# A change to a kernel

A Trainium2 kernel in raw Bass. Each change is traced through the code before it is run; then its result is given, and at the end why.

## The inputs

From the reference program:

~~~python
kernel_name = 'mk_adaln_d2_jaxref_r8_e52c53'
~~~

The reference program's inputs, by name, type and shape:

~~~text
L0_attn_hidden_states: float32 [2, 1024, 256]
L0_attn_W_qkvz: float32 [256, 12288]
L0_attn_W_ba: float32 [256, 64]
L0_attn_conv_w: float32 [8192, 4]
L0_attn_dt_bias: float32 [32]
L0_attn_A_log: float32 [32]
L0_attn_norm_weight: float32 [128]
L0_attn_W_out: float32 [4096, 256]
L0_ffn_W_up: float32 [256, 256]
L0_ffn_W_down: float32 [256, 256]
L0_ffn_W_gate: float32 [8, 256]
L0_ffn_W_expert: float32 [256, 256]
L0_c: float32 [2, 256]
L0_wmod: float32 [256, 1536]
L1_attn_Wq: float32 [256, 256]
L1_attn_bq: float32 [256]
L1_attn_Wk: float32 [256, 64]
L1_attn_bk: float32 [64]
L1_attn_Wv: float32 [256, 64]
L1_attn_bv: float32 [64]
L1_attn_Wo: float32 [256, 256]
L1_attn_bo: float32 [256]
L1_ffn_gate_w: float32 [256, 8]
L1_ffn_w_gate: float32 [8, 256, 176]
L1_ffn_w_up: float32 [8, 256, 176]
L1_ffn_w_down: float32 [8, 176, 256]
L1_c: float32 [2, 256]
L1_wmod: float32 [256, 1536]
~~~

## The kernel

This version passes the check below. Parts that the changes do not touch are left out, as marked.

~~~python
from contextlib import ExitStack
import numpy as np
import concourse.bass as bass
from concourse import mybir
F32 = mybir.dt.float32
BF16 = mybir.dt.bfloat16
I32 = mybir.dt.int32
U32 = mybir.dt.uint32
ALU = mybir.AluOpType
ACT = mybir.ActivationFunctionType
AX = mybir.AxisListType
P = 128
DIM = 256
KT = DIM // P
B = 2
T = 1024
CH = T // P
HK = 16
RATIO = 2
STEPS = HK * CH
M = B * RATIO
LEVELS = 7
# ... lines 23 to 124 left out
def ln_phase(nc, A, sh, sem):
    with ExitStack() as ctx:
# ... lines 127 to 147 left out
        ident = sh.masks[:, 0:P]
# ... lines 149 to 277 left out
def delta_phase(nc, A, sh, sem):
    with ExitStack() as ctx:
# ... lines 280 to 284 left out
        w_out = sb("w_out", [P, 2, RATIO * DIM])
        norm_w = sb("norm_w_sb", [P, 1])
        h_in = [sb(f"h_in{p}", [P, KT, B, P]) for p in range(2)]
        gate = [sb(f"gate_in{p}", [P, 6, B, RATIO]) for p in range(2)]
# ... lines 289 to 291 left out
        squares = sb("squares", [P, 2, B, P])
# ... lines 293 to 296 left out
        qs_scale = [sb(f"qs_scale{p}", [P, B, RATIO]) for p in range(2)]
        g_below = sb("g_below", [P, M, P])
        decay = sb("decay", [P, M, P])
        kkq = sb("kkq", [P, 2, B, P])
        m_neg = [sb(f"m_neg{p}", [P, M, P]) for p in range(2)]
        a_t = [sb(f"a_t{p}", [P, B, RATIO, P]) for p in range(2)]
        z_neg = [sb(f"z_neg{l}", [P, M * P]) for l in range(LEVELS)]
# ... lines 304 to 312 left out
        qs = sb("qs", [P, M, P])
        state = sb("state", [P, B, RATIO, P])
        o = sb("o", [P, M, P])
        z_tanh = sb("z_tanh", [P, M * P])
        z_silu = [sb(f"z_silu{p}", [P, M * P]) for p in range(2)]
        gated = sb("gated", [P, M * P])
# ... lines 319 to 321 left out
        scaled = sb("scaled", [P, M, P])
        o_t = sb("o_t", [P, M, P])
        bank = [ctx.enter_context(nc.psum_tensor(f"bank{k}", [P, 512], F32)) for k in range(8)]
        y = sh.y
        ident = sh.masks[:, 0:P]
        below = sh.masks[:, 3 * P + P:5 * P]
        upto = sh.masks[:, 3 * P:4 * P]
        kkq_mask = sh.masks[:, P:3 * P].rearrange("p (a n) -> p a n", a=2)
        ones = sh.masks[:, 5 * P:5 * P + 1]
        ld_const, ld_wqkv, ld_wz, ld_wout = (sem(n) for n in ("ld_const", "ld_wqkv", "ld_wz", "ld_wout"))
        ld_h, ld_taps, ld_gate = ([sem(f"{n}{p}") for p in range(2)] for n in ("ld_h", "ld_taps", "ld_gate"))
        (pe_proj, pe_z, pe_kkq, pe_dd, pe_v, pe_k, pe_dt, pe_lev_e, pe_lev_l, pe_inv_e, pe_inv_l, pe_ks, pe_qs, pe_u,
         pe_s, pe_o, pe_xt, pe_y) = (
            sem("pe_" + n) for n in ("proj", "z", "kkq", "dd", "v", "k", "dt", "lev_e", "lev_l", "inv_e", "inv_l", "ks",
                                     "qs", "u", "s", "o", "xt", "y"))
        act_raw, act_conv, act_dec, act_k, act_t_e, act_t_l, act_r_e, act_r_l, act_u, act_z, act_xt = (
            sem("act_" + n) for n in ("raw", "conv", "dec", "k", "t_e", "t_l", "r_e", "r_l", "u", "z", "xt"))
        (dve_conv, dve_qkv, dve_kkq, dve_m, dve_v, dve_a, dve_z_e, dve_z_l, dve_rhs, dve_qs, dve_s, dve_o, dve_zs,
         dve_red, dve_y, dve_init) = (
            sem("dve_" + n) for n in ("conv", "qkv", "kkq", "m", "v", "a", "z_e", "z_l", "rhs", "qs", "s", "o", "zs",
                                      "red", "y", "init"))
        (pl_sq, pl_rn, pl_sc, pl_g, pl_r, pl_kd, pl_gt, pl_gsq, pl_on, pl_x) = (
            sem(n) for n in ("pl_sq", "pl_rn", "pl_sc", "pl_g", "pl_r", "pl_kd", "pl_gt", "pl_gsq", "pl_on", "pl_x"))
# ... lines 345 to 356 left out
        def _(sp):
            sp.dma_start(norm_w[:], A["norm_w"]).then_inc(ld_const, 16)
            def chunk(step, kh, c, p, first):
                if not first:
                    sp.wait_ge(pe_z, step - 1)
                sp.dma_start(h_in[p][:], sh.h[:, :, bass.ds(c * (B * P), B * P)].rearrange("p k (b t) -> p k b t", b=B)).then_inc(ld_h[p], 16)
                if not first:
                    sp.wait_ge(dve_conv, (step - 1) * 16)
                sp.dma_start(taps[p][:].rearrange("p a b -> p (a b)"), A["conv_w"][:, bass.ds(kh * 16, 16)]).then_inc(ld_taps[p], 16)
                if not first:
                    sp.wait_ge(dve_s, step - 1)
                    sp.wait_ge(pl_kd, step - 1)
                sp.dma_start(gate[p][:].rearrange("p q b r -> p (q b r)"),
                             sh.gates[:, bass.ds(step, 1)].rearrange("p s q m -> p (s q m)")).then_inc(ld_gate[p], 16)
            def weights(kh, first):
                src = A["L0_attn_W_qkvz"].rearrange("(k p) n -> p k n", p=P)
                if not first:
                    sp.wait_ge(pe_proj, 4 * CH * kh)
                sp.dma_start(w_qkv[:], src[:, :, bass.ds(kh * WCOL, QKV)]).then_inc(ld_wqkv, 16)
            def weights_z(kh, first):
                src = A["L0_attn_W_qkvz"].rearrange("(k p) n -> p k n", p=P)
                if not first:
                    sp.wait_ge(pe_z, CH * kh)
                sp.dma_start(w_z[:], src[:, :, bass.ds(kh * WCOL + QKV, RATIO * P)]).then_inc(ld_wz, 16)
            def weights_out(kh, first):
                src = A["L0_attn_W_out"].rearrange("(h r e) n -> e h r n", e=P, r=RATIO)
                if not first:
                    sp.wait_ge(pe_y, CH * (kh - 1))
                sp.dma_start(w_out[:, bass.ds(kh % 2, 1)].rearrange("p a (r n) -> p (a r) n", r=RATIO),
                             src[:, bass.ds(kh, 1)].rearrange("p a r n -> p (a r) n")).then_inc(ld_wout, 16)
# ... lines 387 to 400 left out
        EARLY, LATE = 4, LEVELS - 4
        cols = lambda m: slice(m * P, (m + 1) * P)
        @block.tensor
        def _(pe):
            def project(i, p, ct):
                j = ct // 2
                if ct == 0:
                    pe.wait_ge(ld_h[p], 16 * (i // 2 + 1))
                    pe.wait_ge(ld_wqkv, weights_count(i))
                out = bank[j][:, (ct % 2) * B * P:(ct % 2 + 1) * B * P]
                for k in range(KT):
                    mm = pe.matmul(out, w_qkv[:, k, ct * P:(ct + 1) * P], h_in[p][:, k].rearrange("p b t -> p (b t)"),
                                   start=(k == 0), stop=(k == KT - 1))
                mm.then_inc(pe_proj, 1)
            def weights_count(i):
                return 16 * (i // CH + 1)
            def body(i, p, nxt, cur, prev, prev2):
                q = 1 - p
                def level(l, n, done):
                    src = z_neg[0] if l == 1 else r_inv[n]
                    for m in range(M):
                        mm = pe.matmul(bank[6][:, m * 64:(m + 1) * 64], m_neg[n][:, m, :],
                                       half(src[:, cols(m)], l, True), start=True, stop=True)
                    mm.then_inc(done, 1)
                def grow(l, n, done):
                    for m in range(M):
                        mm = pe.matmul(bank[7][:, m * 64:(m + 1) * 64], t_inv[n][:, cols(m)],
                                       half(z_neg[l][:, cols(m)], l, True), start=True, stop=True)
                    if l < LEVELS - 1:
                        for m in range(M):
                            mm = pe.matmul(bank[7][:, 256 + m * 64:256 + (m + 1) * 64], z_neg[l][:, cols(m)],
                                           half(t_inv[n][:, cols(m)], l, False), start=True, stop=True)
                    mm.then_inc(done, 1)
                def level_early(l):
                    pe.wait_ge(dve_z_e, EARLY * i + l)
                    if l > 1:
# ... lines 437 to 451 stand in the diff
                    k = l - EARLY
                    if k == 0:
                        pe.wait_ge(act_r_e, (EARLY - 1) * i)
# ... lines 455 to 462 stand in the diff
                    pe.wait_ge(dve_z_l, LATE * (i - 1) + k + 1)
                    if k == 0:
                        pe.wait_ge(act_t_e, EARLY * i)
                        if cur:
# ... lines 467 to 474 stand in the diff
                if not prev and not prev2:
# ... lines 476 to 508 stand in the diff
                        pe.wait_ge(act_raw, 2 * i + 1)
                    for b in range(B):
                        mm = pe.matmul(bank[0][:, b * 256:(b + 1) * 256], kt(q, b), state[:, b].rearrange("p r e -> p (r e)"),
                                       start=True, stop=True)
                    mm.then_inc(pe_ks, 1)
                    if cur:
                        pe.wait_ge(act_raw, 2 * i + 2)
                    for b in range(B):
# ... lines 517 to 601 stand in the diff
                        pe.wait_ge(dve_v, i + 1)
                    else:
                        pe.wait_ge(dve_y, i - 1)
# ... lines 605 to 621 stand in the diff
                        pe.wait_ge(act_k, i + 1)
                    for m in range(M):
# ... lines 624 to 640 stand in the diff
            def raw_copy(i, j):
                act.wait_ge(pe_proj, 4 * i + 2 * j + 2)
                c = i % CH
                for a in range(2):
                    mm = act.activation(raw[:, 2 * j + a, :, bass.ds(c * P + 3, P)],
                                        bank[j][:, a * 256:(a + 1) * 256].rearrange("p (b t) -> p b t", b=B), ACT.Copy)
                mm.then_inc(act_raw, 1)
            def conv_tanh(i, p, j):
                act.wait_ge(dve_conv, 16 * i + 8 * j + 8)
                act.activation(qkv[p][:, 2 * j:2 * j + 2].rearrange("p a b t -> p (a b t)"),
                               conv[:, 2 * j:2 * j + 2].rearrange("p a b t -> p (a b t)"), ACT.Tanh, scale=0.5).then_inc(act_conv, 1)
            def inverse(l, n, r_done, t_done):
                act.activation(half(r_inv[n][:], l, True), bank[7][:, 0:256].rearrange("p (q s) -> p q s", s=1 << l),
                               ACT.Copy).then_inc(r_done, 1)
                if l < LEVELS - 1:
                    act.activation(half(t_inv[n][:], l, False), bank[7][:, 256:512].rearrange("p (q s) -> p q s", s=1 << l),
                                   ACT.Copy).then_inc(t_done, 1)
            def body(i, p, nxt, cur, prev, prev2):
                q = 1 - p
                def early(l):
                    act.wait_ge(pe_inv_e, EARLY * i + l + 1)
                    inverse(l, p, act_r_e, act_t_e)
                def late(l):
                    act.wait_ge(pe_inv_l, LATE * (i - 1) + l - EARLY + 1)
                    inverse(l, q, act_r_l, act_t_l)
                if not prev and not prev2:
                    act.wait_ge(ld_const, 16)
# ... lines 668 to 696 stand in the diff
                    raw_copy(i + 1, 0)
                if prev:
# ... lines 699 to 712 stand in the diff
            def convolve(i, p, j, taps_now):
                c = i % CH
                if 0 in taps_now:
                    dve.wait_ge(act_raw, 2 * i + j + 1)
                    if j == 0:
                        dve.wait_ge(ld_taps[p], 16 * (i // 2 + 1))
                for tap in taps_now:
                    for a in range(2):
                        n = 8 * j + 2 * tap + a
                        src = raw[:, 2 * j + a, :, bass.ds(c * P + tap, P)]
                        dst = conv[:, 2 * j + a]
                        w = taps[p][:, 2 * j + a, tap:tap + 1]
                        if tap == 0:
                            dve.tensor_scalar(dst, src, w, None, ALU.mult).then_inc(dve_conv, 1)
                        else:
                            dve.wait_ge(dve_conv, 16 * i + n - 1)
                            dve.scalar_tensor_tensor(dst, src, w, dst, ALU.mult, ALU.add).then_inc(dve_conv, 1)
            def conv_silu(i, p, j):
                dve.wait_ge(act_conv, 2 * i + j + 1)
                f = lambda t: t[:, 2 * j:2 * j + 2].rearrange("p a b t -> p (a b t)")
                dve.scalar_tensor_tensor(f(qkv[p]), f(qkv[p]), 1.0, f(conv), ALU.add, ALU.mult).then_inc(dve_qkv, 1)
            def join(l, produced, count, done):
                wait_apart(dve, sh, produced, count)
                src = half(bank[6][:], 0, True) if l == 0 else bank[6][:, 0:256].rearrange("p (q s) -> p q s", s=1 << l)
                dve.copy_predicated(half(z_neg[l][:], l, True), sh.level_masks[:, l].rearrange("p (q s) -> p q s", s=1 << l),
                                    src).then_inc(done, 1)
            def body(i, p, nxt, cur, prev, prev2):
                q = 1 - p
                def join_early(l):
                    join(l, pe_lev_e, EARLY * i + l + 1, dve_z_e)
                def join_late(l):
                    join(l, pe_lev_l, LATE * (i - 1) + l - EARLY + 1, dve_z_l)
                if not prev and not prev2:
                    dve.memset(raw[:, :, :, 0:3], 0.0)
                    dve.memset(state[:], 0.0)
                    for l in range(LEVELS):
                        dve.tensor_copy(z_neg[l][:].rearrange("p (m n) -> p m n", m=M), ident.unsqueeze(1).to_broadcast([P, M, P]))
                    dve.wait_ge(ld_const, 16)
# ... lines 751 to 766 stand in the diff
                    for m in range(M):
                        mm = dve.scalar_tensor_tensor(rhs[:, m, :], bank[0][:, cols(m)],
# ... lines 769 to 775 stand in the diff
                    for m in range(M):
                        mm = dve.scalar_tensor_tensor(m_neg[p][:, m, :], decay[:, m, :], beta_r2[p][:, m // RATIO, m % RATIO:m % RATIO + 1],
                                                      kkq[:, 0, m // RATIO, :], ALU.mult, ALU.mult)
                    mm.then_inc(dve_m, 1)
                    dve.wait_ge(pe_dt, i + 1)
                    dve.tensor_tensor(a_t[p][:], bank[5][:].rearrange("p (b r t) -> p b r t", b=B, r=RATIO),
# ... lines 782 to 811 stand in the diff
                if cur:
                    join_early(3)
                if prev:
                    dve.wait_ge(pe_s, i)
                    for m in range(M):
                        b, r = m // RATIO, m % RATIO
# ... lines 818 to 828 stand in the diff
                        mm = dve.scalar_tensor_tensor(o[:, b * RATIO:(b + 1) * RATIO, :], bank[5][:, b * 256:(b + 1) * 256].rearrange("p (r e) -> p r e", r=RATIO),
# ... lines 830 to 854 stand in the diff
                    pool.tensor_tensor(rnorm[p][:].rearrange("p a b -> p (a b)"), norms,
                                       sh.pw[:, 2:3].to_broadcast([P, 4]), ALU.add).then_inc(pl_rn, 1)
                    pool.wait_ge(pl_rn, 2 * i + 1)
                    pool.tensor_tensor(rnorm[p][:].rearrange("p a b -> p (a b)"), rnorm[p][:].rearrange("p a b -> p (a b)"),
                                       sh.pw[:, 0:1].to_broadcast([P, 4]), ALU.pow).then_inc(pl_rn, 1)
                    pool.wait_ge(pl_rn, 2 * i + 2)
                    rk = rnorm[p][:, 1].unsqueeze(2).to_broadcast([P, B, RATIO])
                    rq = rnorm[p][:, 0].unsqueeze(2).to_broadcast([P, B, RATIO])
                    pool.tensor_tensor(beta_r[p][:], gate[p][:, 0], rk, ALU.mult).then_inc(pl_sc, 1)
                    pool.wait_ge(pl_sc, 4 * i + 1)
                    pool.tensor_tensor(beta_r2[p][:], beta_r[p][:], rk, ALU.mult).then_inc(pl_sc, 1)
                    pool.tensor_tensor(qs_scale[p][:], gate[p][:, 3], rq, ALU.mult).then_inc(pl_sc, 1)
# ... lines 867 to 877 stand in the diff
                    pool.wait_ge(dve_z_e, EARLY * i + 1)
                    if prev2:
                        pool.wait_ge(pe_u, i - 1)
                    z0 = half(z_neg[0][:], 1, False)
                    pool.tensor_tensor(half(r_inv[p][:], 1, False), z0, sh.masks[:, 5 * P:6 * P].unsqueeze(2).to_broadcast([P, P, 2]), ALU.mult).then_inc(pl_r, 1)
                if prev2:
                    pool.wait_ge(dve_red, i - 1)
                    pool.tensor_tensor(o_rnorm[:], o_norm[:], sh.pw[:, 3:4].to_broadcast([P, M]), ALU.add).then_inc(pl_on, 1)
                    pool.wait_ge(pl_on, 2 * i - 3)
                    pool.tensor_tensor(o_rnorm[:], o_rnorm[:], sh.pw[:, 0:1].to_broadcast([P, M]), ALU.pow).then_inc(pl_on, 1)
                    pool.wait_ge(pl_on, 2 * i - 2)
                    pool.tensor_tensor(scaled[:], gated[:].rearrange("p (m e) -> p m e", m=M),
                                       o_rnorm[:].unsqueeze(2).to_broadcast([P, M, P]), ALU.mult).then_inc(pl_x, 1)
                if cur:
                    if prev2:
# ... lines 893 to 898 stand in the diff
    wait_apart(dve, sh, S.stats, n + 1)
    dve.bn_aggr(sh.mean_var[w][:], sh.stats[w][:]).then_inc(S.mean, 1)
def ln_pool(pool, sh, w, n, S):
    pool.wait_ge(S.mean, n + 1)
    pool.tensor_tensor(sh.rstd[w][:], sh.mean_var[w][:, 1:2], sh.pw[:, 1:2], ALU.add).then_inc(S.var, 1)
    pool.wait_ge(S.var, n + 1)
    pool.tensor_tensor(sh.rstd[w][:], sh.rstd[w][:], sh.pw[:, 0:1], ALU.pow).then_inc(S.rstd, 1)
def ln_norm(dve, sh, w, n, src, S):
    dve.wait_ge(S.rstd, n + 1)
    dve.tensor_scalar(sh.normed[w][:], src, sh.mean_var[w][:, 0:1], sh.rstd[w][:], ALU.subtract, ALU.mult).then_inc(S.norm, 1)
# ... lines 909 to 911 left out
        mm = pe.transpose(bank[:, k * P:(k + 1) * P], sh.normed[w][:, k * P:(k + 1) * P], sh.masks[:, 0:P])
    mm.then_inc(S.turn, 1)
def ln_modulate(dve, sh, w, n, bank, dst, layer, half_of_layer, b, S):
    dve.wait_ge(S.turn, n + 1)
    for k in range(KT):
        ins = dve.tensor_scalar(dst[:, k, :], bank[:, k * P:(k + 1) * P], sh.mod[:, layer, 3 * half_of_layer + 1, k, b:b + 1],
                                sh.mod[:, layer, 3 * half_of_layer, k, b:b + 1], ALU.mult, ALU.add)
# ... lines 919 to 929 left out
def ffn0_phase(nc, A, sh, sem):
    with ExitStack() as ctx:
# ... lines 932 to 957 left out
        bank = [[ctx.enter_context(nc.psum_tensor(f"f0_{n}{w}", [P, 512], F32)) for w in range(W)] for n in "ab"]
# ... lines 959 to 967 left out
        def _(sp):
# ... lines 969 to 974 left out
            for i in range(PARTS):
                for ct in range(3):
                    rows = P if ct < 2 else 64
                    sp.dma_start(sh.scratch[i, ct * P:ct * P + rows, :], parts[0:rows, i, ct, :]).then_inc(stored, 16)
            sp.wait_ge(stored, 16 * 9)
        @block.vector
        def _(dve):
# ... lines 982 to 988 left out
            with dve.Fori(0, NT // W) as it:
                for w, dc, b in tiles:
                    c = it * (W // B) + dc
                    dve.tensor_tensor(tmp[w][:], xt(c, b, sh.y), sh.gate[:, 0, 0, b, :], ALU.mult).then_inc(yg, 1)
                for w, dc, b in tiles:
                    c, n = it * (W // B) + dc, it * W + w
                    dve.wait_ge(yg, n + 1)
                    dve.tensor_tensor(xt(c, b, sh.x), xt(c, b, sh.x), tmp[w][:], ALU.add).then_inc(x1, 1)
# ... lines 997 to 1009 left out
                dve.tensor_scalar(r1[:], gap[:], 1.0, None, ALU.add).then_inc(rt, 1)
# ... lines 1011 to 1015 left out
                dve.tensor_tensor(route[:], route[:], r1[:], ALU.add).then_inc(rt, 1)
                dve.wait_ge(rt, it * 4 + 4)
                for w, dc, b in tiles:
                    dve.wait_ge(sh_sb, it * W + w + 1)
                    dve.scalar_tensor_tensor(tmp[w][:], bank[0][w][:, 256:512], route[:, w:w + 1], shared[w][:],
                                             ALU.mult, ALU.add).then_inc(moe, 1)
                for w, dc, b in tiles:
                    n = it * W + w
                    dve.wait_ge(moe, it * 2 * W + w + 1)
                    dve.tensor_tensor(tmp[w][:], tmp[w][:], sh.gate[:, 0, 1, b, :], ALU.mult).then_inc(moe, 1)
                for w, dc, b in tiles:
                    c, n = it * (W // B) + dc, it * W + w
                    dve.wait_ge(moe, it * 2 * W + W + w + 1)
                    dve.tensor_tensor(xt(c, b, sh.x), xt(c, b, sh.x), tmp[w][:], ALU.add).then_inc(x2, 1)
# ... lines 1030 to 1038 left out
                for w, dc, b in tiles:
# ... lines 1040 to 1042 left out
                    dve.tensor_tensor(sh.v_aug[:, tile, :, 0:HD], bank[1][w][:, 384:448].rearrange("p (a g d) -> p a g d", a=1, g=NG),
                                      b_v[:].rearrange("p (a g d) -> p a g d", a=1, g=NG), ALU.add).then_inc(v_sb, 1)
# ... lines 1045 to 1141 left out
def attention_phase(nc, A, sh, sem):
    with ExitStack() as ctx:
# ... lines 1144 to 1166 left out
        ident = sh.masks[:, 0:P]
# ... lines 1168 to 1219 left out
        def _(pe):
            def body(u, p, cur, prev, prev2):
                p1, p2 = (p - 1) % BUF, (p - 2) % BUF
                def maximum(n):
# ... lines 1224 to 1226 left out
                    hq, h, qt = t // 16, t // 4 % 4, t % 4
# ... lines 1228 to 1243 left out
                def attend(slot, pair):
                    v, buf, there = (u - 1, p1, prev) if slot > 0 else (u - 2, p2, prev2)
                    if not there:
                        return
                    slot = (slot - 1) % SLOTS
                    hq, kc = slot // KC, slot % KC
                    if pair == 0:
                        pe.wait_ge(exp, 2 * SLOTS * v + 2 * slot + 2)
                        pe.wait_ge(vcp, v + 1)
                        if kc == 0 and (prev2 or hq > 0):
                            pe.wait_ge(o_sb, QH * v + hq)
                    for h in (2 * pair, 2 * pair + 1):
                        mm = pe.matmul(pv_ps[32 * h:32 * h + 32, :], v_unit[buf][:, kc, :], probs[slot % 2][:, h, :],
                                       start=(kc == 0), stop=(kc == KC - 1))
                    if pair == 1:
                        mm.then_inc(mm_pv, 1)
# ... lines 1260 to 1385 left out
def ffn1_phase(nc, A, sh, sem, out):
    with ExitStack() as ctx:
# ... lines 1388 to 1412 left out
        bank = [ctx.enter_context(nc.psum_tensor(f"f1_b{k}", [P, 512], F32)) for k in range(8)]
# ... lines 1414 to 1418 left out
        S = LnSems(sem, "f1")
# ... lines 1420 to 1437 left out
        def _(pe):
            pe.wait_ge(loaded, 128)
            ident = sh.masks[:, 0:P]
# ... lines 1441 to 1618 left out
        sh.gate = sb("mod_gate", [P, 2, 2, B, DIM])
# ... lines 1620 to 1641 left out
def layouts(inp):
# ... lines 1643 to 1670 left out
    for l in range(LEVELS):
        s = 1 << l
        cols = np.array([c for c in range(P) if (c // s) % 2])
# ... lines 1674 to 1685 left out
~~~

## The check

Each version is built for the chip and then run in the instruction-level simulator with its race detector on. The run must end, and the outputs must be finite and agree with the reference within bounds. A version can fail by a data race, a semaphore race, a deadlock, NaN or inf, wrong values, a read of memory that it has not written, or a refusal by the build. The simulator fills memory that was never written with NaN and refuses most reads of bytes that still belong to an earlier tile.

## Change 1, to the kernel above

~~~diff
--- before.py
+++ after.py
@@ -437,15 +437,13 @@
                         pe.wait_ge(act_r_e, (EARLY - 1) * i + l - 1)
                     if l == 2:
                         pe.wait_ge(pl_r, i + 1)
-                    if prev and l < EARLY - 1:
-                        pe.wait_ge(dve_z_l, LATE * (i - 1) + l + 1)
+                    if prev and l == 1:
+                        pe.wait_ge(dve_z_l, LATE * i)
                     level(l, p, pe_lev_e)
                 def grow_early(l):
                     pe.wait_ge(act_t_e, EARLY * i + l)
                     pe.wait_ge(dve_z_e, EARLY * i + l + 1)
                     if prev and l == 1:
-                        pe.wait_ge(act_t_l, (LATE - 1) * (i - 1) + 2)
-                    if prev and l == 2:
                         pe.wait_ge(act_r_l, LATE * i)
                     grow(l, p, pe_inv_e)
                 def level_late(l):
@@ -455,8 +453,8 @@
                         pe.wait_ge(dve_z_e, EARLY * i)
                     else:
                         pe.wait_ge(act_r_l, LATE * (i - 1) + k)
-                        if cur:
-                            pe.wait_ge(dve_z_e, EARLY * i + k)
+                        if cur and k == 2:
+                            pe.wait_ge(dve_z_e, EARLY * i + 1)
                     level(l, q, pe_lev_l)
                 def grow_late(l):
                     k = l - EARLY
@@ -467,8 +465,8 @@
                             pe.wait_ge(act_dec, i + 1)
                     else:
                         pe.wait_ge(act_t_l, (LATE - 1) * (i - 1) + k)
-                        if cur:
-                            pe.wait_ge(act_t_e, EARLY * i + k)
+                        if cur and k == 2:
+                            pe.wait_ge(act_t_e, EARLY * i + 1)
                     grow(l, q, pe_inv_l)
                 kt = lambda pp, b: qkv[pp][:, 1, b, :]
                 qt = lambda pp, b: qkv[pp][:, 0, b, :]
@@ -476,33 +474,7 @@
                     pe.wait_ge(ld_const, 16)
                     for ct in range(4):
                         project(0, 0, ct)
-                if prev:
-                    level_late(4)
-                if cur:
-                    pe.wait_ge(dve_qkv, 2 * i + 1)
-                    if prev2:
-                        pe.wait_ge(dve_o, i - 1)
-                    for b in range(B):
-                        pe.matmul(bank[5][:, b * P:(b + 1) * P], kt(p, b), kt(p, b), start=True, stop=True)
-                    for b in range(B):
-                        mm = pe.matmul(bank[5][:, (B + b) * P:(B + b + 1) * P], kt(p, b), qt(p, b), start=True, stop=True)
-                    mm.then_inc(pe_kkq, 1)
-                    pe.wait_ge(pl_g, i + 1)
-                    if prev:
-                        pe.wait_ge(act_t_e, EARLY * i)
-                        pe.wait_ge(act_r_e, (EARLY - 1) * i)
-                    pe.matmul(bank[7][:], upto, g_below[:].rearrange("p m s -> p (m s)"), start=True, stop=True).then_inc(pe_dd, 1)
-                    if prev2:
-                        pe.wait_ge(dve_s, i - 1)
-                    for b in range(B):
-                        pe.transpose(bank[4][:, b * P:(b + 1) * P], kt(p, b), ident)
-                    pe.wait_ge(pl_sq, i + 1)
-                    for a in range(2):
-                        for b in range(B):
-                            mm = pe.matmul(bank[4][:, 256 + a * B + b:257 + a * B + b], squares[:, a, b, :], ones,
-                                           start=True, stop=True)
-                    mm.then_inc(pe_k, 1)
-                if prev:
+                def keys_state():
                     if prev2:
                         pe.wait_ge(dve_s, i - 1)
                     if cur:
@@ -517,85 +489,74 @@
                         mm = pe.matmul(bank[1][:, b * 256:(b + 1) * 256], qt(q, b), state[:, b].rearrange("p r e -> p (r e)"),
                                        start=True, stop=True)
                     mm.then_inc(pe_qs, 1)
-                    grow_late(4)
-                if cur:
-                    pe.wait_ge(act_dec, i + 1)
-                    pe.wait_ge(dve_kkq, i + 1)
-                    for m in range(M):
-                        mm = pe.transpose(bank[5][:, cols(m)], decay[:, m, :], ident)
-                    mm.then_inc(pe_dt, 1)
-                    pe.wait_ge(dve_m, i + 1)
+                def exponents():
+                    pe.wait_ge(pl_g, i + 1)
                     if prev:
-                        pe.wait_ge(dve_z_l, LATE * (i - 1) + 1)
-                    for m in range(M):
-                        mm = pe.transpose(bank[6][:, cols(m)], m_neg[p][:, m, :], ident)
-                    mm.then_inc(pe_lev_e, 1)
-                if prev:
-                    level_late(5)
-                if prev2:
-                    pe.wait_ge(pl_x, i - 1)
-                    pe.wait_ge(dve_zs, i if cur or prev else i - 1)
-                    for m in range(M):
-                        mm = pe.transpose(bank[2][:, cols(m)], scaled[:, m, :], ident)
-                    mm.then_inc(pe_xt, 1)
-                if cur:
-                    pe.wait_ge(dve_z_e, EARLY * i + 1)
-                    if prev:
-                        pe.wait_ge(act_t_l, (LATE - 1) * (i - 1) + 1)
-                    for m in range(M):
-                        mm = pe.transpose(bank[7][:, cols(m)], z_neg[0][:, cols(m)], ident)
-                    mm.then_inc(pe_inv_e, 1)
-                if prev:
-                    grow_late(5)
-                if cur:
-                    level_early(1)
-                if prev2:
-                    pe.wait_ge(act_xt, i - 1)
-                    pe.wait_ge(act_u, i - 1)
-                    kh = (i - 2) // CH
-                    pe.wait_ge(ld_wout, 16 * (kh + 1))
-                    for b in range(B):
-                        for r in range(RATIO):
-                            mm = pe.matmul(bank[3][:, b * 256:(b + 1) * 256], o_t[:, b * RATIO + r, :],
-                                           w_out[:, bass.ds(kh % 2, 1), r * DIM:(r + 1) * DIM].rearrange("p a n -> p (a n)"),
-                                           start=(r == 0), stop=(r == RATIO - 1))
-                    mm.then_inc(pe_y, 1)
-                if cur:
+                        pe.wait_ge(act_t_e, EARLY * i)
+                        pe.wait_ge(act_r_e, (EARLY - 1) * i)
+                    pe.matmul(bank[7][:], upto, g_below[:].rearrange("p m s -> p (m s)"), start=True, stop=True).then_inc(pe_dd, 1)
+                def project_z():
                     pe.wait_ge(ld_wz, weights_count(i))
-                    if prev2:
-                        pe.wait_ge(act_xt, i - 1)
-                    elif prev:
+                    if not prev:
+                        pe.wait_ge(ld_h[p], 16)
+                    else:
                         pe.wait_ge(dve_zs, i)
                     for b in range(B):
                         for k in range(KT):
                             mm = pe.matmul(bank[2][:, b * 256:(b + 1) * 256], h_in[p][:, k, b, :], w_z[:, k, :],
                                            start=(k == 0), stop=(k == KT - 1))
                     mm.then_inc(pe_z, 1)
-                if prev:
-                    level_late(6)
-                if cur:
-                    grow_early(1)
+                def keys_tokens():
+                    pe.wait_ge(dve_qkv, 2 * i + 1)
+                    if prev2:
+                        pe.wait_ge(dve_s, i - 1)
+                    for b in range(B):
+                        pe.transpose(bank[4][:, b * P:(b + 1) * P], kt(p, b), ident)
+                    pe.wait_ge(pl_sq, i + 1)
+                    for a in range(2):
+                        for b in range(B):
+                            mm = pe.matmul(bank[4][:, 256 + a * B + b:257 + a * B + b], squares[:, a, b, :], ones,
+                                           start=True, stop=True)
+                    mm.then_inc(pe_k, 1)
+                def keys_keys():
+                    if prev2:
+                        pe.wait_ge(dve_o, i - 1)
+                    for b in range(B):
+                        pe.matmul(bank[5][:, b * P:(b + 1) * P], kt(p, b), kt(p, b), start=True, stop=True)
+                    for b in range(B):
+                        mm = pe.matmul(bank[5][:, (B + b) * P:(B + b + 1) * P], kt(p, b), qt(p, b), start=True, stop=True)
+                    mm.then_inc(pe_kkq, 1)
+                def turn_decay():
+                    pe.wait_ge(act_dec, i + 1)
+                    pe.wait_ge(dve_kkq, i + 1)
+                    for m in range(M):
+                        mm = pe.transpose(bank[5][:, cols(m)], decay[:, m, :], ident)
+                    mm.then_inc(pe_dt, 1)
+                def turn_m():
+                    pe.wait_ge(dve_m, i + 1)
+                    if prev:
+                        pe.wait_ge(dve_z_l, LATE * (i - 1) + 2)
+                    for m in range(M):
+                        mm = pe.transpose(bank[6][:, cols(m)], m_neg[p][:, m, :], ident)
+                    mm.then_inc(pe_lev_e, 1)
+                def turn_blocks():
+                    pe.wait_ge(dve_z_e, EARLY * i + 1)
+                    if prev:
+                        pe.wait_ge(act_t_l, (LATE - 1) * i)
+                    for m in range(M):
+                        mm = pe.transpose(bank[7][:, cols(m)], z_neg[0][:, cols(m)], ident)
+                    mm.then_inc(pe_inv_e, 1)
+                def turn_v():
                     pe.wait_ge(dve_qkv, 2 * i + 2)
                     if prev2:
+                        pe.wait_ge(act_u, i - 1)
                         pe.wait_ge(dve_y, i - 1)
                     elif prev:
-                        pe.wait_ge(act_u, i - 1)
+                        pe.wait_ge(dve_v, i)
                     for m in range(M):
                         mm = pe.transpose(bank[3][:, cols(m)], qkv[p][:, 2 + m % RATIO, m // RATIO, :], ident)
                     mm.then_inc(pe_v, 1)
-                if nxt:
-                    if prev:
-                        pe.wait_ge(dve_rhs, i)
-                    else:
-                        pe.wait_ge(act_raw, 1)
-                    project(i + 1, q, 0)
-                if prev:
-                    grow_late(6)
-                if cur:
-                    level_early(2)
-                if nxt:
-                    project(i + 1, q, 1)
-                if prev:
+                def updates():
                     pe.wait_ge(dve_rhs, i)
                     pe.wait_ge(act_r_l, LATE * i)
                     if cur:
@@ -605,17 +566,7 @@
                     for m in range(M):
                         mm = pe.matmul(bank[3][:, cols(m)], r_inv[q][:, cols(m)], rhs[:, m, :], start=True, stop=True)
                     mm.then_inc(pe_u, 1)
-                if cur:
-                    grow_early(2)
-                if nxt:
-                    if prev:
-                        pe.wait_ge(dve_qs, i)
-                    else:
-                        pe.wait_ge(act_raw, 2)
-                    project(i + 1, q, 2)
-                if cur:
-                    level_early(3)
-                if prev:
+                def state_update():
                     pe.wait_ge(act_u, i)
                     pe.wait_ge(pl_kd, i)
                     if cur:
@@ -624,17 +575,96 @@
                         mm = pe.matmul(bank[4][:, cols(m)], k_dec[q][:, m // RATIO, m % RATIO, :], u[:, m, :],
                                        start=True, stop=True)
                     mm.then_inc(pe_s, 1)
-                if nxt:
-                    project(i + 1, q, 3)
-                if cur:
-                    grow_early(3)
-                if prev:
+                def attend():
                     if cur:
                         pe.wait_ge(dve_a, i + 1)
                     for m in range(M):
                         mm = pe.matmul(bank[5][:, cols(m)], a_t[q][:, m // RATIO, m % RATIO, :], u[:, m, :],
                                        start=True, stop=True)
                     mm.then_inc(pe_o, 1)
+                def turn_output():
+                    pe.wait_ge(pl_x, i - 1)
+                    if cur:
+                        pe.wait_ge(dve_zs, i + 1)
+                    for m in range(M):
+                        mm = pe.transpose(bank[2][:, cols(m)], scaled[:, m, :], ident)
+                    mm.then_inc(pe_xt, 1)
+                def project_output():
+                    pe.wait_ge(act_xt, i - 1)
+                    if prev:
+                        pe.wait_ge(act_u, i)
+                    else:
+                        pe.wait_ge(dve_y, i - 1)
+                    kh = (i - 2) // CH
+                    pe.wait_ge(ld_wout, 16 * (kh + 1))
+                    for b in range(B):
+                        for r in range(RATIO):
+                            mm = pe.matmul(bank[3][:, b * 256:(b + 1) * 256], o_t[:, b * RATIO + r, :],
+                                           w_out[:, bass.ds(kh % 2, 1), r * DIM:(r + 1) * DIM].rearrange("p a n -> p (a n)"),
+                                           start=(r == 0), stop=(r == RATIO - 1))
+                    mm.then_inc(pe_y, 1)
+                def project_next(ct):
+                    if ct == 0:
+                        pe.wait_ge(*((dve_rhs, i) if prev else (act_raw, 1)))
+                    if ct == 2:
+                        pe.wait_ge(*((dve_qs, i) if prev else (act_raw, 2)))
+                    project(i + 1, q, ct)
+                if prev:
+                    keys_state()
+                    level_late(4)
+                if cur:
+                    exponents()
+                    project_z()
+                if prev:
+                    grow_late(4)
+                if cur:
+                    keys_tokens()
+                    keys_keys()
+                if prev:
+                    level_late(5)
+                if cur:
+                    turn_decay()
+                if prev:
+                    grow_late(5)
+                if cur:
+                    turn_m()
+                if prev:
+                    level_late(6)
+                if cur:
+                    turn_blocks()
+                    turn_v()
+                if prev:
+                    grow_late(6)
+                if nxt:
+                    project_next(0)
+                if cur:
+                    level_early(1)
+                if nxt:
+                    project_next(1)
+                if prev:
+                    updates()
+                if cur:
+                    grow_early(1)
+                if prev:
+                    state_update()
+                if cur:
+                    level_early(2)
+                if nxt:
+                    project_next(2)
+                if cur:
+                    grow_early(2)
+                if prev:
+                    attend()
+                if prev2:
+                    turn_output()
+                if cur:
+                    level_early(3)
+                if nxt:
+                    project_next(3)
+                if prev2:
+                    project_output()
+                if cur:
+                    grow_early(3)
             turns(pe, body)
         @block.scalar
         def _(act):
@@ -668,29 +698,25 @@
                     act.wait_ge(dve_init, 1)
                     for j in range(2):
                         raw_copy(0, j)
-                    for j in range(2):
-                        conv_tanh(0, 0, j)
+                    conv_tanh(0, 0, 0)
                 if cur:
                     act.wait_ge(pe_dd, i + 1)
                     act.activation(decay[:].rearrange("p m s -> p (m s)"), bank[7][:], ACT.Exp).then_inc(act_dec, 1)
+                    act.wait_ge(pe_z, i + 1)
+                    act.activation(z_tanh[:], bank[2][:], ACT.Tanh, scale=0.5).then_inc(act_z, 1)
+                if prev:
+                    late(4)
+                if cur:
                     act.wait_ge(pe_k, i + 1)
                     if prev:
                         act.wait_ge(pl_kd, i)
                     act.activation(k_norms[:], bank[4][:, 0:B * P + 2 * B], ACT.Copy).then_inc(act_k, 1)
                 if prev:
-                    late(4)
-                if prev2:
-                    act.wait_ge(pe_xt, i - 1)
-                    act.activation(o_t[:].rearrange("p m t -> p (m t)"), bank[2][:], ACT.Copy, scale=norm_w[:]).then_inc(act_xt, 1)
-                if cur:
+                    late(5)
+                if cur:
+                    conv_tanh(i, p, 1)
                     act.wait_ge(pe_inv_e, EARLY * i + 1)
                     act.activation(t_inv[p][:], bank[7][:], ACT.Copy).then_inc(act_t_e, 1)
-                if prev:
-                    late(5)
-                if cur:
-                    act.wait_ge(pe_z, i + 1)
-                    act.activation(z_tanh[:], bank[2][:], ACT.Tanh, scale=0.5).then_inc(act_z, 1)
-                    early(1)
                 if prev:
                     late(6)
                 if nxt:
@@ -699,14 +725,17 @@
                     act.wait_ge(pe_u, i)
                     act.activation(u[:].rearrange("p m e -> p (m e)"), bank[3][:], ACT.Copy).then_inc(act_u, 1)
                 if cur:
+                    early(1)
                     early(2)
                 if nxt:
+                    conv_tanh(i + 1, q, 0)
+                if prev2:
+                    act.wait_ge(pe_xt, i - 1)
+                    act.activation(o_t[:].rearrange("p m t -> p (m t)"), bank[2][:], ACT.Copy, scale=norm_w[:]).then_inc(act_xt, 1)
+                if nxt:
                     raw_copy(i + 1, 1)
                 if cur:
                     early(3)
-                if nxt:
-                    conv_tanh(i + 1, q, 0)
-                    conv_tanh(i + 1, q, 1)
             turns(act, body)
         @block.vector
         def _(dve):
@@ -751,16 +780,9 @@
                     dve.tensor_scalar(norm_w[:], norm_w[:], float(P) ** 0.5, None, ALU.mult)
                     dve.memset(y[:], 0.0).then_inc(dve_init, 1)
                     dve.wait_ge(dve_init, 1)
-                    for j in range(2):
-                        convolve(0, 0, j, range(4))
-                    for j in range(2):
-                        conv_silu(0, 0, j)
-                if prev:
-                    join_late(4)
-                if cur:
-                    dve.wait_ge(pe_kkq, i + 1)
-                    dve.tensor_tensor(kkq[:], bank[5][:].rearrange("p (a b s) -> p a b s", a=2, b=B),
-                                      kkq_mask.unsqueeze(2).to_broadcast([P, 2, B, P]), ALU.mult).then_inc(dve_kkq, 1)
+                    dve.sem_inc(dve_y, 1)
+                    convolve(0, 0, 0, range(4))
+                    conv_silu(0, 0, 0)
                 if prev:
                     dve.wait_ge(pe_ks, i)
                     dve.wait_ge(dve_v, i)
@@ -769,7 +791,26 @@
                                                       ks_scale[q][:, m // RATIO, m % RATIO:m % RATIO + 1], v_beta[:, m, :],
                                                       ALU.mult, ALU.add)
                     mm.then_inc(dve_rhs, 1)
-                if cur:
+                    join_late(4)
+                    if prev2:
+                        dve.wait_ge(dve_o, i - 1)
+                    dve.wait_ge(pe_qs, i)
+                    dve.tensor_tensor(qs[:], bank[1][:].rearrange("p (m e) -> p m e", m=M),
+                                      qs_scale[q][:].rearrange("p b r -> p (b r)").unsqueeze(2).to_broadcast([P, M, P]),
+                                      ALU.mult).then_inc(dve_qs, 1)
+                if cur:
+                    convolve(i, p, 1, range(2))
+                    dve.wait_ge(pe_kkq, i + 1)
+                    dve.tensor_tensor(kkq[:], bank[5][:].rearrange("p (a b s) -> p a b s", a=2, b=B),
+                                      kkq_mask.unsqueeze(2).to_broadcast([P, 2, B, P]), ALU.mult).then_inc(dve_kkq, 1)
+                if prev:
+                    join_late(5)
+                if cur:
+                    if prev2:
+                        dve.wait_ge(pl_gt, i - 1)
+                    dve.wait_ge(act_z, i + 1)
+                    dve.scalar_tensor_tensor(z_silu[p][:], z_tanh[:], 1.0, bank[2][:], ALU.add, ALU.mult).then_inc(dve_zs, 1)
+                    convolve(i, p, 1, range(2, 4))
                     dve.wait_ge(act_dec, i + 1)
                     dve.wait_ge(dve_kkq, i + 1)
                     dve.wait_ge(pl_sc, 4 * i + 2)
@@ -782,30 +823,18 @@
                                       kkq[:, 1].unsqueeze(2).to_broadcast([P, B, RATIO, P]), ALU.mult).then_inc(dve_a, 1)
                     join_early(0)
                 if prev:
-                    join_late(5)
+                    join_late(6)
+                if cur:
+                    conv_silu(i, p, 1)
                 if prev2:
                     dve.wait_ge(pl_gsq, i - 1)
                     dve.tensor_reduce(o_norm[:], gated_sq[:], AX.X, ALU.add).then_inc(dve_red, 1)
-                if prev:
-                    dve.wait_ge(pe_qs, i)
-                    dve.tensor_tensor(qs[:], bank[1][:].rearrange("p (m e) -> p m e", m=M),
-                                      qs_scale[q][:].rearrange("p b r -> p (b r)").unsqueeze(2).to_broadcast([P, M, P]),
-                                      ALU.mult).then_inc(dve_qs, 1)
-                if cur:
-                    join_early(1)
-                if prev:
-                    join_late(6)
-                if prev2:
-                    dve.wait_ge(pe_y, i - 1)
-                    yt = y[:, bass.ds((i - 2) % CH, 1)].rearrange("p c b d -> p (c b d)")
-                    dve.tensor_tensor(yt, bank[3][:], yt, ALU.add).then_inc(dve_y, 1)
-                if cur:
-                    dve.wait_ge(act_z, i + 1)
-                    dve.scalar_tensor_tensor(z_silu[p][:], z_tanh[:], 1.0, bank[2][:], ALU.add, ALU.mult).then_inc(dve_zs, 1)
+                if cur:
                     dve.wait_ge(pe_v, i + 1)
                     dve.tensor_tensor(v_beta[:], bank[3][:].rearrange("p (m e) -> p m e", m=M),
                                       beta_r[p][:].rearrange("p b r -> p (b r)").unsqueeze(2).to_broadcast([P, M, P]),
                                       ALU.mult).then_inc(dve_v, 1)
+                    join_early(1)
                     join_early(2)
                 if nxt:
                     convolve(i + 1, q, 0, range(4))
@@ -818,11 +847,6 @@
                         mm = dve.scalar_tensor_tensor(state[:, b, r, :], state[:, b, r, :], gate[q][:, 5, b, r:r + 1],
                                                       bank[4][:, cols(m)], ALU.mult, ALU.add)
                     mm.then_inc(dve_s, 1)
-                if nxt:
-                    convolve(i + 1, q, 1, range(2))
-                    conv_silu(i + 1, q, 0)
-                    convolve(i + 1, q, 1, range(2, 4))
-                if prev:
                     dve.wait_ge(pe_o, i)
                     dve.wait_ge(dve_qs, i)
                     for b in range(B):
@@ -830,25 +854,39 @@
                                                       rnorm[q][:, 0, b:b + 1], qs[:, b * RATIO:(b + 1) * RATIO, :], ALU.mult, ALU.add)
                     mm.then_inc(dve_o, 1)
                 if nxt:
-                    conv_silu(i + 1, q, 1)
+                    conv_silu(i + 1, q, 0)
+                if prev2:
+                    dve.wait_ge(pe_y, i - 1)
+                    yt = y[:, bass.ds((i - 2) % CH, 1)].rearrange("p c b d -> p (c b d)")
+                    dve.tensor_tensor(yt, bank[3][:], yt, ALU.add).then_inc(dve_y, 1)
             turns(dve, body)
-            dve.wait_ge(dve_y, STEPS)
+            dve.wait_ge(dve_y, STEPS + 1)
         @block.gpsimd
         def _(pool):
             def body(i, p, nxt, cur, prev, prev2):
                 q = 1 - p
-                if cur:
-                    pool.wait_ge(ld_gate[p], 16 * (i // 2 + 1))
-                    if prev:
-                        pool.wait_ge(pe_dd, i)
+                def below_sums(n, r, first):
+                    pool.wait_ge(ld_gate[r], 16 * (n // 2 + 1))
+                    if not first:
+                        pool.wait_ge(pe_dd, n)
                     pool.tensor_tensor(g_below[:], below.unsqueeze(1).to_broadcast([P, M, P]),
-                                       gate[p][:, 1].rearrange("p b r -> p (b r)").unsqueeze(2).to_broadcast([P, M, P]),
+                                       gate[r][:, 1].rearrange("p b r -> p (b r)").unsqueeze(2).to_broadcast([P, M, P]),
                                        ALU.mult).then_inc(pl_g, 1)
+                if not prev and not prev2:
+                    below_sums(0, 0, True)
+                if cur:
                     pool.wait_ge(dve_qkv, 2 * i + 1)
                     if prev:
                         pool.wait_ge(pe_k, i)
                     pool.tensor_tensor(squares[:].rearrange("p a b t -> p (a b t)"), qkv[p][:, 0:2].rearrange("p a b t -> p (a b t)"),
                                        qkv[p][:, 0:2].rearrange("p a b t -> p (a b t)"), ALU.mult).then_inc(pl_sq, 1)
+                if prev2:
+                    pool.wait_ge(dve_o, i - 1)
+                    pool.wait_ge(dve_zs, i - 1)
+                    if not isinstance(i, int) or i > 2:
+                        pool.wait_ge(pl_x, i - 2)
+                    pool.tensor_tensor(gated[:], o[:].rearrange("p m e -> p (m e)"), z_silu[p][:], ALU.mult).then_inc(pl_gt, 1)
+                if cur:
                     pool.wait_ge(act_k, i + 1)
                     if prev2:
                         pool.wait_ge(dve_o, i - 1)
@@ -867,11 +905,6 @@
                     pool.wait_ge(pl_sc, 4 * i + 3)
                     pool.tensor_tensor(ks_scale[p][:], gate[p][:, 2], beta_r2[p][:], ALU.mult).then_inc(pl_sc, 1)
                 if prev2:
-                    pool.wait_ge(dve_o, i - 1)
-                    pool.wait_ge(dve_zs, i - 1)
-                    if not isinstance(i, int) or i > 2:
-                        pool.wait_ge(pl_x, i - 2)
-                    pool.tensor_tensor(gated[:], o[:].rearrange("p m e -> p (m e)"), z_silu[p][:], ALU.mult).then_inc(pl_gt, 1)
                     pool.wait_ge(pl_gt, i - 1)
                     pool.tensor_tensor(gated_sq[:].rearrange("p m e -> p (m e)"), gated[:], gated[:], ALU.mult).then_inc(pl_gsq, 1)
                 if cur:
@@ -893,6 +926,8 @@
                         pool.wait_ge(pe_s, i - 1)
                     pool.tensor_tensor(k_dec[p][:], k_tok.unsqueeze(2).to_broadcast([P, B, RATIO, P]),
                                        gate[p][:, 4].unsqueeze(3).to_broadcast([P, B, RATIO, P]), ALU.mult).then_inc(pl_kd, 1)
+                if nxt:
+                    below_sums(i + 1, q, False)
             turns(pool, body)
 def ln_vector(dve, sh, w, n, src, S):
     dve.bn_stats(sh.stats[w][:], src).then_inc(S.stats, 1)
~~~

### Trace

1. Hunks in order.
   - PE level/grow helpers: waits guarding banks 6 and 7 change (`dve_z_l`, `act_t_l`, `act_r_l`, `dve_z_e`, `act_t_e`).
   - PE body: blocks become named functions and are reordered. `project_z` moves early, `turn_output`/`project_output` late. Banks 0 to 7 are all touched.
   - ACT: `z_tanh`, `k_norms`, `conv_tanh(i,p,1)` and `o_t` are reordered, and only `conv_tanh(0,0,0)` stays in the prelude.
   - DVE: `dve.sem_inc(dve_y, 1)`. `rhs`, `qs`, `z_silu`, second-half convolution and `y` move, and the final wait becomes `STEPS + 1`.
   - Pool: `g_below` for the next step is made at the end of a body, and `gated` moves before the norms.

2. Bank 6, general i≥1. `level_late(4)` waits `dve_z_e` 4i, so join 3 of the last body has read. `grow_late(4)` waits `dve_z_l` 3(i-1)+1 before `level_late(5)` writes. `turn_m` waits 3(i-1)+2. `level_late(6)` waits `dve_z_e` 4i+1, the read of `turn_m`. `level_early(1)` waits `dve_z_l` 3i, and later early levels wait `dve_z_e` 4i+l. The dropped k==1 wait guarded an interleaving that is gone: `turn_m` now follows level 5. Every overwrite is covered.

3. Bank 7. `exponents` waits `act_t_e` 4i and `act_r_e` 3i. `grow_late(4)` waits `act_dec` i+1. `grow_late(5)` waits `act_t_l` 2(i-1)+1, with `level_late(5)` having waited `act_r_l` 3(i-1)+1. `turn_blocks` overwrites all 512 columns: it waits `act_t_l` 2i, and `level_late(6)` has waited `act_r_l` 3(i-1)+2. `grow_late(6)` waits `act_t_e` 4i+1. `grow_early(1)` waits `act_r_l` 3i. At i=STEPS the `act_dec` wait is absent, but so is the write. Closed.

4. Bank 2. Does `project_z` overwrite `turn_output`'s data of body i-1? It waits only `dve_zs` i. `project_output` in body i-1 already waited `act_xt` i-2, exactly that copy, earlier on PE. In body i, `turn_output` waits `dve_zs` i+1, and DVE took `act_z` i+1 first, so both readers are done. At i=0, `ld_h[p]` 16 covers the first chunk. `z_tanh` is overwritten only after `pe_z` i+1, which follows `dve_zs` i.

5. Bank 3 and the shifted `dve_y`. After `sem_inc` the count is 1. Body 2 makes it 2, and body i makes it i. `turn_v` in body i waits `dve_y` i-1: the add of body i-1.
   - i=1: `dve_v` 1 covers body 0.
   - i=2: `act_u` 1 covers `updates` of body 1, and `dve_y` 1 is the seed. Can the body 2 add meet that wait instead? It needs `pe_y` 1, issued later by PE, so no.
   - i=3: `dve_y` 2 is body 2's add.
   - `updates` waits `dve_v` i+1, and `project_output` waits `act_u` i.
   - i=STEPS: `updates` waits `dve_y` STEPS-1, the last body's add.
   - i=STEPS+1: `project_output` waits `dve_y` STEPS, and the body makes STEPS+1, the closing wait. The counts agree.

6. Banks 0 and 1. `keys_state` waits `act_raw` 2i+1 and 2i+2, both made in body i-1. `project_next(0)` waits `dve_rhs` i, and `project_next(2)` waits `dve_qs` i. At i=0 they take `act_raw` 1 and 2. At i=STEPS no projection intervened. The `dve_s` i-1 wait follows `rhs` and `qs` of the previous body on DVE's FIFO.

7. Banks 4 and 5. `keys_tokens` waits `dve_s` i-1, and `state_update` then has the `act_k` i+1 wait. At i=1, `act_t_e` values waited in body 0 follow `act_k` on ACT. `keys_keys` waits `dve_o` i-1, `turn_decay` waits `dve_kkq`, and `attend` waits `dve_a` i+1. At i=STEPS `updates` waits `dve_rhs` i, issued after the previous `dve_o`. Closed.

8. Convolution. `dve_conv` order: step i half 0 ends at 16i+8 (body i-1), half 1 at 16i+16 (body i), then i+1. `act_conv` goes 2i+1, 2i+2, 2i+3, and `dve_qkv` likewise. Is `taps[p]` replaced before half 1 reads it? The load for step i+2 waits `dve_conv` 16(i+1), past half 1. Does `raw_copy(i+1,1)` touch columns still read? Reads end at cP+130 and the next write begins at cP+131. At a head change it writes columns 3 to 130, away from c=7. ACT writes `qkv[q][:, 0:2]` late in body i, after `keys_state` by way of `pe_inv_l`.

9. Gates. `below_sums(i+1,q)` waits `ld_gate[q]` and `pe_dd` i+1, so both the source and the old `g_below` are safe. `gate[q]` is reloaded after `dve_s` i and `pl_kd` i, the last readers of step i-1. `pl_g` i+1 exists before body i: body 0's comes from `below_sums(0, 0, True)`. The later reload waits `pl_kd` of that step, which Pool issues after the read.

10. Is there a cycle through that DMA? Pool's end of body i needs `dve_s` i. DVE needs `pe_lev_e` for join 3 and `pe_s` i. PE reaches `level_early(3)` after `turn_output`, needing `pl_x` i-1, which Pool makes before `below_sums`. No cycle. `chunk(i+1)`'s h load needs chunk i's gate issued, which needs `dve_s` i-1: the body before. The placement of the weight calls on SP is left out; `pe_z` comes earlier and `weights_out` asks only for `pe_y` CH*(kh-1), a head behind.

11. Cross-engine walk of a middle body.
    - PE ks, qs, level 4 lets DVE do `rhs`, join 4, `qs`. Grow 4 follows, then ACT late(4), which comes after `pe_dd` and `pe_z`, both already issued.
    - `keys_tokens` needs `pl_sq`, made from `dve_qkv` 2i+1 of body i-1. `k_norms` then feeds `pl_sc`. DVE `kkq`, join 5 and `z_silu` need `pe_kkq`, level 5 and `pl_gt` i-1. Pool reaches `gated` right after the squares.
    - `turn_decay`, grow 5 and `turn_m` alternate with `dve_kkq`, join 5 and `dve_m`. Then join 0, level 6, `turn_blocks`.
    - `turn_v` needs `dve_qkv` 2i+2: DVE's convolution taps 2 and 3 are before join 0, and ACT's `conv_tanh(i,p,1)` stands before its `pe_inv_e` wait. DVE takes join 6 first, which PE issued before `turn_v`. No cycle.
    - ACT late(6), `raw_copy(i+1,0)`, `u`, early(1), early(2) match PE grow 6, projections 0 and 1, `updates`, early grows 1 and 2. `conv_tanh(i+1,q,0)` needs DVE's convolution after join 2, which is available. `o_t` precedes `raw_copy(i+1,1)`, as PE's `turn_output` precedes projection 3. `project_output` finds `act_xt`, then grow 3 runs.

12. Reused SBUF.
    - `o`: `gated` of step i-2 reads it before DVE writes step i-1, by `pl_gt` i-1, or `pl_gsq` i-1 when cur is false.
    - `z_silu[p]` is guarded by `pl_gt` i-1.
    - `gated` waits `pl_x` i-2, as before.
    - `scaled` has no direct `pe_xt` wait. `dve_red` i-1 follows DVE's `pe_y` i-2 wait at the end of body i-1, and PE issued `pe_xt` i-2 before that `pe_y`. The Trainium skill's TensorE page says matmuls complete in program order.
    - `o_t`: `pe_xt` i-1 follows `pe_y` i-2 on PE.
    - `u`: `pe_u` i follows `pe_o` i-1.
    - `rhs`: DVE waited `pe_s` i-1, after `pe_u` i-1.
    - `k_norms` retains its `pl_kd` i wait, and `decay` follows `pe_dd` i+1.

13. Operands: the moved instructions keep their shapes and engines, and Pool still touches SBUF only. `sem_inc` is the one new call, and it comes on DVE's queue before any add that increments `dve_y`.

14. Weighing: no fault is met. The riskiest new access is `turn_v` and `project_output` sharing bank 3 across bodies, closed by `dve_y` i-1 with its seed of 1 and by `act_u` i. The remaining risk lies in left-out lines, the SP order and `sem_inc`. The forecast is a pass.

Verdict before the run: it passes the check (chance of passing: 84 in 100).

### Result

The version passed the check.

## Why change 1 passed

A near version failed with a data race:

~~~text
RaceCondition: Single-core race (core 0)
WRITE(qs) without proper synchronization with prior op READ(qs) which is DVE instruction #274, but this WRITE is only synchronized with DVE instructions through #273.
Prior Instruction I-2598 : DVE TensorScalarPtr wait:S[dve_qs]>=1 out=[dt.float32@o_set:[[512, 128], [1, 256]]] in=[dt.float32@bank5_set:[[512, 128], [1, 256]], dt.float32@rnorm0_set:[[4, 128], [1, 1]], dt.float32@qs_set:[[512, 128], [1, 256]]] op0=AluOpType.mult reverse0=False op1=AluOpType.add reverse1=False apply_transpose=False is_tensor_scalar_addr=False is_scalar_tensor_tensor=True is_tensor_tensor_scan=False negate_second_output=False 
[cut]
~~~

From that version to this one:

~~~diff
--- before.py
+++ after.py
@@ -793,4 +793,6 @@
                     mm.then_inc(dve_rhs, 1)
                     join_late(4)
+                    if prev2:
+                        dve.wait_ge(dve_o, i - 1)
                     dve.wait_ge(pe_qs, i)
                     dve.tensor_tensor(qs[:], bank[1][:].rearrange("p (m e) -> p m e", m=M),
~~~

The riskiest place is the reuse of the single buffer `qs` on DVE. Late in body i-1 stand the `o` instructions, which read `qs`. Body i now rewrites it right after `join_late(4)`.

In the earlier kernel the `qs` write stood below `dve.wait_ge(pl_gsq, i - 1)` and `dve.wait_ge(pe_kkq, i + 1)`. Pool's `gated` and the PE block that increments `pe_kkq` each wait `dve_o` i-1 first, so either chain proved the reads done. The change moves the write above both waits. `dve.wait_ge(dve_o, i - 1)` replaces them. It is met by the last `o` instruction of body i-1, so it asks for nothing later and closes no cycle. With prev2 false there is no earlier reader.

The near version differs only by this wait. Its message names a WRITE of `qs` against READ #274, ordered only through #273. The reader has `wait:S[dve_qs]>=1` and `rnorm0_set`, which fits body 1, so the write is likely body 2's.

The rule comes from the message: the checker wants a same-engine write after read on DVE ordered by a wait or an explicit drain. The Trainium skill (VectorE page) measures only read after write without a wait. It does not say what this write after read does on a chip (not run).

The trace in hindsight. The forecast was right. Step 12 should have decided it, but its list of reused SBUF has `o`, `z_silu[p]`, `gated`, `scaled`, `o_t`, `u`, `rhs`, `k_norms` and `decay`, never `qs`. The added `dve_o` wait is tested nowhere on DVE. Step 7 closes bank 5 at i=STEPS on `dve_rhs` i being "issued after the previous `dve_o`". Another chain is the `act_r_l` wait in `updates`, reached through join 5, which DVE issues after its `dve_o` wait. The pass settles, for the simulator, the doubt about `sem_inc` and the left-out SP order that step 14 kept open.

To carry over. When a write to a single-buffered tile moves earlier on its own engine, list the waits it used to stand behind and check that one still proves the previous body's readers complete, even when those readers are on the same queue.
